# A change to a kernel

A Trainium2 kernel in raw Bass. Each change is traced through the code before it is run; then its result is given, and at the end why.

## The inputs

The reference program's inputs, by name, type and shape:

~~~text
x: float32 [2, 1024, 256]
cond_256: float32 [2, 64]
mask_SxS_bk1: bool [1024, 1024]
L0_cond_rms_w: float32 [256]
L0_cond_wg_W: float32 [256, 8]
L0_cond_wg_b: float32 [8]
L0_cond_gg_W: float32 [64, 8]
L0_cond_gg_b: float32 [8]
L0_cond_W1: float32 [8, 256, 512]
L0_cond_b1: float32 [8, 512]
L0_cond_W2: float32 [8, 512, 512]
L0_cond_b2: float32 [8, 512]
L0_cond_W3: float32 [8, 512, 256]
L0_cond_b3: float32 [8, 256]
L0_attn_Wqkv: float32 [256, 768]
L0_attn_bqkv: float32 [768]
L0_attn_Wg: float32 [256, 682]
L0_attn_bg: float32 [682]
L0_attn_Wu: float32 [256, 682]
L0_attn_bu: float32 [682]
L0_attn_Wd: float32 [682, 256]
L0_attn_bd: float32 [256]
L0_attn_g1: float32 [256]
L0_attn_b1: float32 [256]
L0_attn_g2: float32 [256]
L0_attn_b2: float32 [256]
L0_cond2_Wq: float32 [256, 256]
L0_cond2_Wk: float32 [256, 256]
L0_cond2_Wv: float32 [256, 256]
L0_cond2_Wo: float32 [256, 256]
L0_cond2_rms_scale: float32 [256]
L0_cond2_Wc: float32 [512, 64]
L0_cond2_bc: float32 [512]
L0_ffn_gate_w: float32 [16, 256]
L0_ffn_w_gate: float32 [16, 256, 128]
L0_ffn_w_up: float32 [16, 256, 128]
L0_ffn_w_down: float32 [16, 128, 256]
L0_ffn_sw_gate: float32 [256, 128]
L0_ffn_sw_up: float32 [256, 128]
L0_ffn_sw_down: float32 [128, 256]
~~~

## The kernel

This version passes the check below. Parts that the changes do not touch are left out, as marked.

~~~python
from contextlib import ExitStack
import concourse.bass as bass
from concourse import mybir
ALU = mybir.AluOpType
ACT = mybir.ActivationFunctionType
F32 = mybir.dt.float32
F32R = mybir.dt.float32r
BF16 = mybir.dt.bfloat16
I32 = mybir.dt.int32
U32 = mybir.dt.uint32
U8 = mybir.dt.uint8
AX = mybir.AxisListType
P = 128
GT = 512
ET = 256
PASSES = ((0, 0), (0, 1), (1, 0))
# ... lines 17 to 19 left out
        self.eng, self.sem, self.base, self.k = eng, sem, 0, 0
    def on(self, eng):
        self.eng = eng
        return self
    def link(self, ins):
        self.k += 1
        ins.then_inc(self.sem, 1)
        self.eng.wait_ge(self.sem, self.base + self.k)
def adaln_block(nc, d, out):
    T, D = d["x"].shape
    B = d["cond"].shape[0]
    S = T // B
    C = d["cond"].shape[1]
    NT, KC, G = T // P, D // P, T // GT
    TG = GT // P
    NB = NT // B
    E1, _, M1 = d["W1"].shape
    MC = M1 // P
# ... lines 38 to 40 left out
    E2, _, H2 = d["w_gate"].shape
    HD = 16
    NH = D // HD
    HC = NH // KC
    VW = HD + 2
    LW = D + 2
    QT = S // P
    with ExitStack() as ctx:
        def sem(name):
            return ctx.enter_context(nc.semaphore(name))
        def sb(name, shape, dt=F32):
            return ctx.enter_context(nc.sbuf_tensor(name, shape, dt))
        psum = ctx.enter_context(nc.psum_tensor("psum", [P, 8, GT], F32))
        ps = [psum[:, i, :] for i in range(8)]
        ident = sb("ident", [P, P])
        act_hi = sb("act_hi", [P, KC, T], F32R)
        act_lo = sb("act_lo", [P, KC, T], F32R)
        actT = (act_hi, act_lo)
        y = sb("y", [P, NT, D])
        TILES = 2 * T // ET + 2 * (E1 - 2) + 2
        LONG = (TILES + T // ET) * ET
        x_rows = nc.dram_tensor("x_rows", [LONG, D], F32, kind="Internal").ap()
        y_rows = nc.dram_tensor("y_rows", [LONG, D], F32, kind="Internal").ap()
        top2 = sb("top2", [P, NT, 8])
        place = sb("place", [P, NT, 2], U32)
        tiles = sb("tiles", [P, 3, E1], I32)
        dve_chain = Chain(None, sem("dve_chain"))
        turned, hi_done, lo_done = sem("tr_turned"), sem("tr_hi"), sem("tr_lo")
        turns_done = [0]
# ... lines 70 to 75 left out
                def _(pe):
                    for u in range(KC * G):
                        k, g = u % KC, u // KC
                        if u >= 4:
                            pe.wait_ge(lo_done, n0 + u - 3)
                        for j in range(TG):
                            t = pe.transpose(ps[u % 4][:, j * P:(j + 1) * P],
                                             src[:, g * TG + j, k * P:(k + 1) * P], ident[:, :])
                        t.then_inc(turned, 1)
                @block.scalar
                def _(act):
                    for u in range(KC * G):
                        k, g = u % KC, u // KC
                        act.wait_ge(turned, n0 + u + 1)
                        act.activation(act_hi[:, k, g * GT:(g + 1) * GT], ps[u % 4][:, :],
                                       ACT.Copy).then_inc(hi_done, 1)
                @block.vector
                def _(dve):
                    for u in range(KC * G):
                        k, g = u % KC, u // KC
                        sl = slice(g * GT, (g + 1) * GT)
                        dve.wait_ge(hi_done, n0 + u + 1)
                        dve.tensor_tensor(act_lo[:, k, sl], ps[u % 4][:, :], act_hi[:, k, sl],
                                          ALU.subtract).then_inc(lo_done, 1)
        def norm_rows(chain, act_req, act_ack, n_done, var_ap, tmp, eps, scale=1.0):
# ... lines 101 to 113 left out
                def sbl(name, shape, dt=F32):
                    return st.enter_context(nc.sbuf_tensor(name, shape, dt))
# ... lines 116 to 291 left out
        def stage_experts1():
            win, wsp = [sem(f"e1_win{n}") for n in range(3)], sem("e1_wsplit")
# ... lines 294 to 305 left out
            with ExitStack() as st:
                def sbl(name, shape, dt=F32):
                    return st.enter_context(nc.sbuf_tensor(name, shape, dt))
# ... lines 309 to 315 left out
                rawb, bias = sbl("e1_rawb", [P, 2, MC]), sbl("e1_bias", [P, 2, 2, MC])
                rawb3, bias3 = sbl("e1_rawb3", [P, D]), sbl("e1_bias3", [P, 2, D])
                block = st.enter_context(nc.Block())
                def experts(eng, between, step):
                    def turn(t, last):
                        for par in range(2):
                            e = bass.ds(2 * t + par, 1)
                            count = eng.value_load(tiles[0:1, 0, e], min_val=2, max_val=T // ET)
                            first = eng.value_load(tiles[0:1, 1, e], min_val=0, max_val=TILES - 3)
# ... lines 325 to 332 left out
                    first = eng.value_load(tiles[0:1, 1, E1 - 1:E1], min_val=0, max_val=TILES - 3)
# ... lines 334 to 339 left out
                def _(sp):
                    def load_weights(e):
                        for n, (name, (o, o_end, c)) in enumerate(zip(("W1", "W2", "W3"), PARTS)):
                            src = d[name].rearrange("e (c p) n -> p e c n", p=P)[:, bass.ds(e, 1), :, :]
# ... lines 344 to 369 left out
                def _(pe):
# ... lines 371 to 377 left out
                    def hidden(wt, o, kc, src, n, half):
                        for m in range(MC):
# ... lines 380 to 382 left out
                            bank = ps[c // 2][:, (c % 2) * ET:(c % 2 + 1) * ET]
# ... lines 384 to 412 left out
                def _(act):
# ... lines 414 to 418 left out
                    def step(n, par, par3, at):
# ... lines 420 to 422 left out
                        for c in range(CH):
# ... lines 424 to 428 left out
                            act.activation(u[:, c // 2, c % 2, :], ps[c // 2][:, (c % 2) * ET:(c % 2 + 1) * ET],
                                           ACT.Relu, bias=bias[:, par, c // MC, c % MC:c % MC + 1]).then_inc(evac, 1)
# ... lines 431 to 434 left out
                def _(pool):
# ... lines 436 to 442 left out
                    first = pool.value_load(tiles[0:1, 1, E1 - 1:E1], min_val=0, max_val=TILES - 3)
                    with pool.Fori(first + count + 1, LONG // ET) as n:
                        pool.dma_start(rows(y_rows, n), tile4(nobody)).then_inc(unused, 16)
                    def step(n, par, par3, _):
                        for c in range(CP):
# ... lines 448 to 450 left out
                            pool.tensor_tensor(h[1][:, k:k + 2, :], u[:, c, :, :], h[0][:, k:k + 2, :],
                                               ALU.subtract).then_inc(h_s, 1)
# ... lines 453 to 457 left out
                def _(dve):
# ... lines 459 to 461 left out
                    def split_weights(par, e, n):
# ... lines 463 to 469 left out
                        dve.tensor_tensor(w[par][1][:, o:o_end], raw[:, o:o_end], w[par][0][:, o:o_end],
                                          ALU.subtract).then_inc(wsp, 1)
                    def rows_lo(n):
                        dve.wait_ge(xhi, n + 1)
                        dve.tensor_tensor(xs[1][:, :, :], ps[5][:, :].rearrange("p (k t) -> p k t", k=KC),
                                          xs[0][:, :, :], ALU.subtract).then_inc(xsp, 1)
                    def hi(n, c):
                        h = (h1, h2)[c // (CP // 2)]
                        k = 2 * (c % (CP // 2))
                        dve.wait_ge(evac, (n + 1) * CH + 2 * c + 2)
                        dve.tensor_copy(h[0][:, k:k + 2, :], u[:, c, :, :]).then_inc(h_hi, 1)
                    def output(n, par3):
                        dve.wait_ge(o_ps, n + 1)
                        dve.wait_ge(stored, (n + 1) * 16)
                        dve.tensor_tensor(yo[:, :, :], ps[4][:, :].rearrange("p (j d) -> p j d", j=TT),
                                          bias3[:, par3, :].unsqueeze(1).to_broadcast([P, TT, D]),
                                          ALU.add).then_inc(o_add, 1)
                    def step(n, par, par3, at):
                        def next_weights(part):
                            if at is not None and not (at[2] and at[1]):
                                if part == 0:
                                    ch.base, ch.k = before + (2 * at[0] + at[1]) * 5, 0
                                split_weights(1 - par, 2 * at[0] + at[1] + 1, part)
                        for c in range(CP // 2):
                            hi(n, c)
                        next_weights(0)
                        output(n, par3)
                        rows_lo(n + 1)
                        next_weights(1)
                        for c in range(CP // 2, CP):
                            hi(n, c)
                        next_weights(2)
                    for n in range(3):
                        split_weights(0, 0, n)
                    before = ch.k
                    rows_lo(0)
# ... lines 506 to 607 stand in the diff
                        pool.memset(kt_s[p_][0][:, 2 * D:2 * D + 2].bitcast(F32), 0.0).then_inc(ones, 1)
                        pool.memset(kt_s[p_][1][:, 2 * D:2 * D + 2].bitcast(F32), 0.0).then_inc(ones, 1)
# ... lines 610 to 654 stand in the diff
                last = dve.bn_stats(stats[:, i, :], src[:, i, :])
            ch.link(last)
            for i in range(NT):
                last = dve.bn_aggr(mv[:, i, :], stats[:, i, :])
            ch.link(last)
            norm_rows(ch, req, ack, n_done, mv[:, :, 1], rstd[:, :], eps)
            for i in range(NT):
                last = dve.tensor_scalar(src[:, i, :], src[:, i, :], mv[:, i, 0:1], rstd[:, i:i + 1],
                                         ALU.subtract, ALU.mult)
            ch.link(last)
# ... lines 665 to 709 stand in the diff
            h32d, ops, used = sem("ff_h32"), sem("ff_ops"), sem("ff_used")
            req, ack, gin = sem("ff_req"), sem("ff_ack"), sem("ff_gin")
            padded = sem("ff_padded")
            with ExitStack() as st:
                def sbl(name, shape, dt=F32):
                    return st.enter_context(nc.sbuf_tensor(name, shape, dt))
                raw = sbl("ff_raw", [P, KC, F])
                wg = [sbl(f"ff_wg{h}", [P, KC, FC * P], F32R) for h in "hl"]
                wu = [sbl(f"ff_wu{h}", [P, KC, FC * P], F32R) for h in "hl"]
                wd = [sbl(f"ff_wd{h}", [P, FC, D], F32R) for h in "hl"]
                bg, bu = sbl("ff_bg", [P, FC]), sbl("ff_bu", [P, FC])
                sl_sb, h32 = sbl("ff_silusb", [P, 2, GT]), sbl("ff_h32sb", [P, 2, GT])
                hh = [sbl(f"ff_h{h}", [P, FC, GT], F32R) for h in "hl"]
                gb = sbl("ff_gb", [P, 3, D])
                stats, mv, rstd = sbl("ff_stats", [P, NT, 6]), sbl("ff_mv", [P, NT, 2]), sbl("ff_rstd", [P, NT])
                block = st.enter_context(nc.Block())
                @block.sync
                def _(sp):
                    sp.wait_ge(padded, 2)
                    sp.dma_start(raw[:, :, :], d["Wg"].rearrange("(k p) n -> p k n", p=P)).then_inc(w_in, 16)
                    for v, s_ in ((bg, "bg"), (bu, "bu")):
                        sp.dma_start(v[:, 0:FC - 1], d[s_ + "_cols"]).then_inc(gin, 16)
                        sp.dma_start(v[0:FR, FC - 1:FC], d[s_][(FC - 1) * P:F].rearrange("(p a) -> p a", a=1), allow_slow_non_contiguous=True).then_inc(gin, 16)
                    for n, name in enumerate(("g2", "be2", "bd")):
                        sp.dma_start(gb[:, n, :], d[name].partition_broadcast(P)).then_inc(gin, 16)
                    sp.wait_ge(wsp, 1)
                    sp.dma_start(raw[:, :, :], d["Wu"].rearrange("(k p) n -> p k n", p=P)).then_inc(w_in, 16)
                    sp.wait_ge(wsp, 2)
                    rawd = raw[:, :, :].rearrange("p k n -> p (k n)")
                    sp.dma_start(rawd[:, 0:(FC - 1) * D].rearrange("p (c n) -> p c n", n=D),
                                 d["Wd"][0:(FC - 1) * P].rearrange("(c p) n -> p c n", p=P)).then_inc(w_in, 16)
                    sp.wait_ge(wsp, 3)
                    sp.dma_start(rawd[0:FR, 0:D], d["Wd"][(FC - 1) * P:F]).then_inc(w_in, 16)
                @block.tensor
                def _(pe):
                    def up(s):
                        g, m = s // FC, s % FC
                        for v, (wt, bank) in enumerate(((wg, ps[s % 2]), (wu, ps[2 + s % 2]))):
                            if s == 0:
                                pe.wait_ge(wsp, v + 1)
# ... lines 750 to 756 left out
                    def down(g):
                        if g == 0:
                            pe.wait_ge(wsp, 4)
# ... lines 760 to 776 left out
                def _(act):
                    act.wait_ge(gin, 16 * 7)
                    for s in range(G * FC):
# ... lines 780 to 783 left out
                        act.activation(sl_sb[:, s % 2, :], ps[s % 2][:, :], ACT.Silu,
                                       bias=bg[:, m:m + 1]).then_inc(sil, 1)
# ... lines 786 to 788 left out
                def _(pool):
                    pool.memset(bg[:, FC - 1:FC], 0.0).then_inc(padded, 1)
                    pool.memset(bu[:, FC - 1:FC], 0.0).then_inc(padded, 1)
                    for s in range(G * FC):
                        m = s % FC
                        pool.wait_ge(hhi, s + 1)
                        pool.tensor_tensor(hh[1][:, m, :], h32[:, s % 2, :], hh[0][:, m, :],
                                           ALU.subtract).then_inc(hsp, 1)
# ... lines 797 to 840 left out
        def stage_residual():
            xin, radd = [sem(f"re_x{g}") for g in range(G)], sem("re_add")
            with ExitStack() as st:
# ... lines 844 to 846 left out
                def _(sp):
                    for g in range(G):
                        sp.dma_start(xk[:, g * TG:(g + 1) * TG, :], x_tok[:, g * TG:(g + 1) * TG, :]).then_inc(xin[g], 16)
                @block.vector
                def _(dve):
                    for g in range(G):
                        sl = slice(g * TG, (g + 1) * TG)
                        dve.wait_ge(xin[g], 16)
                        dve.tensor_tensor(y[:, sl, :], y[:, sl, :], xk[:, sl, :], ALU.add).then_inc(radd, 1)
        def stage_project(kT, v_tok, n_live, live_at, mbias, pen, onesb, identb):
            w_in, wsp = sem("pj_win"), sem("pj_wsplit")
            qps, qhi, qlo, vps, vev = (sem(f"pj_{x}") for x in ("qps", "qhi", "qlo", "vps", "vev"))
            m_in, cnt_in, cnt_ps, mready, cset = (sem(f"pj_{x}") for x in ("min", "cntin", "cntps", "mready", "cset"))
            with ExitStack() as st:
                def sbl(name, shape, dt=F32):
                    return st.enter_context(nc.sbuf_tensor(name, shape, dt))
# ... lines 863 to 867 left out
                cnt, rc, keys = sbl("pj_cnt", [P, QT]), sbl("pj_rc", [P, QT]), sbl("pj_keys", [P, QT])
# ... lines 869 to 873 left out
                def _(sp):
                    for n, name in enumerate(("WqT", "WkT", "WvT")):
                        sp.dma_start(raw[:, n, :, :], d[name].rearrange("(k p) n -> p k n", p=P)).then_inc(w_in, 16)
                    sp.dma_start(m32[:, :, :], d["mask"].rearrange("(q p) t -> p q t", p=P)).then_inc(m_in, 16)
                @block.gpsimd
                def _(pool):
                    pool.memset(one[:, :], 1.0).then_inc(cset, 1)
                    pool.iota(rank[:, :], pattern=[[1, QT]], base=0, channel_multiplier=0,
                              allow_small_or_imprecise_dtypes=True).then_inc(cset, 1)
# ... lines 883 to 909 left out
                def _(act):
                    for u in range(2 * KC * G):
                        m, g = u // G % KC, u % G
                        dst = (qp, kT)[u // (KC * G)][0]
                        act.wait_ge(qps, u + 1)
                        act.activation(dst[:, m, g * GT:(g + 1) * GT], ps[u % 4][:, :], ACT.Copy).then_inc(qhi, 1)
                    for i in range(NT):
                        act.wait_ge(vps, i + 1)
                        act.activation(v_tok[:, i, :], ps[4 + i % 3][:, 0:D], ACT.Copy).then_inc(vev, 1)
                @block.vector
                def _(dve):
# ... lines 921 to 924 left out
                    for u in range(2 * KC * G):
                        m, g = u // G % KC, u % G
                        hi, lo = (qp, kT)[u // (KC * G)]
# ... lines 928 to 955 left out
        def stage_attention(kT, v_tok, n_live, live_at, mbias, pen, identb):
# ... lines 957 to 960 left out
            with ExitStack() as st:
                def sbl(name, shape, dt=F32):
                    return st.enter_context(nc.sbuf_tensor(name, shape, dt))
# ... lines 964 to 1109 left out
                def _(dve):
# ... lines 1111 to 1114 left out
                    LAG = 4
# ... lines 1116 to 1165 left out
                def sbl(name, shape, dt=F32):
                    return st.enter_context(nc.sbuf_tensor(name, shape, dt))
# ... lines 1168 to 1177 left out
                def _(sp):
                    sp.dma_start(raw[:, :, :], d["WoT"].rearrange("(k p) n -> p k n", p=P)).then_inc(w_in, 16)
                    sp.dma_start(wc[:, :], d["WcT"]).then_inc(cin, 16)
                    sp.dma_start(cT[:, :], d["condT"]).then_inc(cin, 16)
                    sp.dma_start(bc[:, :], d["bc"].partition_broadcast(P)).then_inc(cin, 16)
                    sp.dma_start(rs[:, :], d["rms_scale"].partition_broadcast(P)).then_inc(cin, 16)
# ... lines 1184 to 1232 left out
        def stage_gate2(xc, comb):
            names = ("gin", "sq", "gate_rows", "gps", "gsp", "lps", "ein", "eout", "isq", "iroot")
            gin, sq, r1, gps, gsp, lps, ein, eout, isq, iroot = (sem(f"g2_{x}") for x in names)
            with ExitStack() as st:
                def sbl(name, shape, dt=F32):
                    return st.enter_context(nc.sbuf_tensor(name, shape, dt))
# ... lines 1239 to 1246 left out
                def _(sp):
                    sp.dma_start(gw[:, :], d["gate_w"]).then_inc(gin, 16)
# ... lines 1249 to 1306 left out
        def stage_experts2(comb):
            names = ("wsp", "dve", "hps", "sil", "h32", "hhi", "hsp", "ops", "used", "out")
            win = [sem(f"e2_win{n}") for n in range(2)]
            wsp, dch, hps, sil, h32d, hhi, hsp, ops, used, stored = (sem(f"e2_{x}") for x in names)
            LAG = 2
# ... lines 1312 to 1316 left out
            with ExitStack() as st:
                def sbl(name, shape, dt=F32):
                    return st.enter_context(nc.sbuf_tensor(name, shape, dt))
# ... lines 1320 to 1325 left out
                def _(sp):
                    def load(e, slot):
                        for name, o, c, n in (("w_gate", 0, KC, H2), ("w_up", OU, KC, H2), ("w_down", OD, 1, D)):
                            src = d[name].rearrange("e (c p) n -> p e c n", p=P)[:, bass.ds(e, 1), :, :]
# ... lines 1330 to 1399 left out
                def _(pool):
                    def body(s, step, *_):
                        if s is None:
                            return
                        pool.wait_ge(hhi, step + 1)
                        pool.tensor_tensor(hh[1][:, s % HS, :], h32[:, s % 2, :], hh[0][:, s % HS, :],
                                           ALU.subtract).then_inc(hsp, 1)
                    hidden_steps(pool, body)
                @block.vector
                def _(dve):
                    dve.nop().then_inc(h32d, 2)
                    dve.nop().then_inc(used, 4)
                    def split(par, loads, ch):
                        dve.wait_ge(win[par], 48 * loads)
                        ch.link(dve.tensor_copy(w[par][0][:, :], raw[:, par, :]))
                        dve.tensor_tensor(w[par][1][:, :], raw[:, par, :], w[par][0][:, :], ALU.subtract).then_inc(wsp, 1)
# ... lines 1416 to 1418 left out
                    def body(s, step, out_s, t, last_turn):
                        if s is not None:
# ... lines 1421 to 1424 left out
                            dve.tensor_tensor(h32[:, s % 2, :], ps[2 + s % 2][:, :], sl_sb[:, s % 2, :],
                                              ALU.mult).then_inc(h32d, 1)
                            dve.wait_ge(h32d, step + 3)
                            dve.tensor_copy(hh[0][:, s % HS, :], h32[:, s % 2, :]).then_inc(hhi, 1)
                        if out_s is not None:
                            g = out_s % G
                            first = (step - LAG) * TG
                            for j in range(TG):
                                i = g * TG + j
                                dve.wait_ge(ops, first + j + 1)
                                dve.wait_ge(used, first + 1)
                                dve.scalar_tensor_tensor(out=y[:, i, :], in0=ps[4 + j][:, 0:D],
                                                         scalar=comb[:, i, bass.ds(2 * t + out_s // G, 1)],
                                                         in1=y[:, i, :], op0=ALU.mult, op1=ALU.add).then_inc(used, 1)
                            if g == G - 1 and s is not None:
                                par = out_s // G
                                if not (last_turn and par):
                                    chains[par].base, chains[par].k = t + 1, 0
                                    split(par, t + 2, chains[par])
# ... lines 1444 to 1455 stand in the diff
        v_tok = sb("v_tok", [P, NT, D])
        with ExitStack() as st:
            def sbm(name, shape, dt=F32):
                return st.enter_context(nc.sbuf_tensor(name, shape, dt))
            kT = [sbm(f"kT{h}", [P, KC, T], F32R) for h in "hl"]
            mbias = sbm("mbias", [P, QT, S], BF16)
            n_live, live_at = sbm("n_live", [P, 1], I32), sbm("live_at", [P, 8], I32)
            pen, identb = sbm("pen", [P, QT]), sbm("identb", [P, P], BF16)
            stage_project(kT, v_tok, n_live, live_at, mbias, pen, None, identb)
            stage_attention(kT, v_tok, n_live, live_at, mbias, pen, identb)
        transpose_stage(v_tok)
        comb = sb("comb", [P, NT, E2 + 1])
# ... lines 1468 to 1509 left out
~~~

## The check

Each version is built for the chip and then run in the instruction-level simulator with its race detector on. The run must end, and the outputs must be finite and agree with the reference within bounds. A version can fail by a data race, a semaphore race, a deadlock, NaN or inf, wrong values, a read of memory that it has not written, or a refusal by the build. The simulator fills memory that was never written with NaN and refuses most reads of bytes that still belong to an earlier tile.

## Change 1, to the kernel above

~~~diff
--- before.py
+++ after.py
@@ -506,102 +506,196 @@
                     dve.wait_ge(zeroed, 5)
                     n = experts(dve, lambda *_: None, step)
                     output(n, 1)
-        def stage_combine():
-            gathered, added = [sem(f"co_in{g}") for g in range(G)], sem("co_add")
-            with ExitStack() as st:
-                two = st.enter_context(nc.sbuf_tensor("co_two", [P, NT, 2, D], F32))
-                block = st.enter_context(nc.Block())
-                @block.gpsimd
-                def _(pool):
-                    for i in range(NT):
-                        for n in range(2):
-                            pool.indirect_dma_start(
-                                out=two[:, i, n, :], out_offset=None, in_=y_rows,
-                                in_offset=bass.IndirectOffsetOnAxis(ap=place[:, i, n:n + 1], axis=0))\
-                                .then_inc(gathered[i // TG], 16)
-                @block.vector
-                def _(dve):
-                    for g in range(G):
-                        dve.wait_ge(gathered[g], 16 * 2 * TG)
-                        for i in range(g * TG, (g + 1) * TG):
-                            dve.tensor_scalar(y[:, i, :], two[:, i, 0, :], top2[:, i, 0:1], None,
-                                              ALU.mult).then_inc(added, 1)
-                        dve.wait_ge(added, (g + 1) * TG)
-                        for i in range(g * TG, (g + 1) * TG):
-                            dve.scalar_tensor_tensor(out=y[:, i, :], in0=two[:, i, 1, :], scalar=top2[:, i, 1:2],
-                                                     in1=y[:, i, :], op0=ALU.mult, op1=ALU.add)
         def weights_split(dve, ch, pairs, done):
             for raw, hi, lo in pairs:
                 ch.link(dve.tensor_copy(hi, raw))
                 dve.tensor_tensor(lo, raw, hi, ALU.subtract).then_inc(done, 1)
-        def stage_linear_attention():
-            kvh = [ctx.enter_context(nc.sbuf_tensor(f"la_kv{h}", [P, B, KC, LW], F32R)) for h in "hl"]
-            w_in, wsp = sem("la_win"), sem("la_wsplit")
-            qps, qu, qm, qe = sem("la_qps"), sem("la_qu"), sem("la_qm"), sem("la_qe")
-            kps, kt, ke, ks = sem("la_kps"), sem("la_kt"), sem("la_ke"), sem("la_ks")
-            kvps, kvs, ones = sem("la_kvps"), sem("la_kvs"), sem("la_ones")
+        def norm_root(chain, req, var_ap, tmp, eps, scale=1.0):
+            chain.eng.tensor_scalar(tmp, var_ap, scale, eps, ALU.mult, ALU.add).then_inc(req, 1)
+        def stage_linear_attention(qp):
+            gathered = [sem(f"la_in{g}") for g in range(G)]
+            w_in, wsp, ones, gin = sem("la_win"), sem("la_wsplit"), sem("la_ones"), sem("la_gin")
+            half, summed = sem("la_half"), sem("la_summed")
+            qps, qact, qsum, qhi = sem("la_qps"), sem("la_qact"), sem("la_qsum"), sem("la_qhi")
+            kps, kt, ke, ksum, khi = sem("la_kps"), sem("la_kt"), sem("la_ke"), sem("la_ksum"), sem("la_khi")
+            qlo, klo = [sem(f"la_qlo{n}") for n in range(2)], [sem(f"la_klo{n}") for n in range(2)]
+            kvps, kvdone, nps, nuse = sem("la_kvps"), sem("la_kvdone"), sem("la_nps"), sem("la_nuse")
+            rreq, root, normed = sem("la_rreq"), sem("la_root"), sem("la_normed")
+            n0 = turns_done[0]
+            turns_done[0] += 2 * KC * G
             with ExitStack() as st:
                 def sbl(name, shape, dt=F32):
                     return st.enter_context(nc.sbuf_tensor(name, shape, dt))
+                two = sbl("la_two", [P, NT, 2, D])
                 raw = sbl("la_raw", [P, KC, 3 * D])
                 w = [sbl(f"la_w{h}", [P, KC, 3 * D], F32R) for h in "hl"]
                 bq, bkv = sbl("la_bq", [P, KC]), sbl("la_bkv", [P, 2 * D])
-                qu_sb, qe_sb = sbl("la_qusb", [P, 2, GT]), sbl("la_qesb", [P, 2, GT])
-                kv32, kme = sbl("la_kv32", [P, 2, 2 * D]), sbl("la_kme", [P, 2, D])
+                qe_sb, qr_sb = sbl("la_qesb", [P, 2, GT]), sbl("la_qrsb", [P, 2, GT])
+                KS = 3
+                kv32, ke_sb = sbl("la_kv32", [P, KS, 2 * D]), sbl("la_kesb", [P, KS, D])
                 kt_s = [[sbl(f"la_kt{p}{h}", [P, 2 * D + 2], F32R) for h in "hl"] for p in range(2)]
+                kvh = [sbl(f"la_kv{h}", [P, B, KC, LW], F32R) for h in "hl"]
+                den = sbl("la_den", [P, NT])
+                stats, mv, rstd = sbl("la_stats", [P, NT, 6]), sbl("la_mv", [P, NT, 2]), sbl("la_rstd", [P, NT])
+                gb = sbl("la_gb", [P, 2, D])
                 block = st.enter_context(nc.Block())
                 NQ = KC * G
+                OL = NB // TG
+                KLAG = 2
+                order = []
+                for i in range(-1, NT):
+                    if i == -1:
+                        order += [("t", k) for k in range(KC)]
+                    elif i % TG == 0:
+                        order += [("q", i // TG * KC + k) for k in range(KC)]
+                    if i >= 0 and i % TG == 1 and i // TG + 1 < G:
+                        order += [("t", (i // TG + 1) * KC + k) for k in range(KC)]
+                    if i >= NT - TG:
+                        order += [("o", (i - NT + TG) * 2 + k) for k in range(2)]
+                order += [("o", NB + k) for k in range(NB)] + [("r", k) for k in range(NQ)]
+                assert B == 2 and NB == 2 * TG
+                bank_of = {u: ps[(0, 1, 2, 7)[n % 4]] for n, u in enumerate(order)}
+                before = {u: order[n - 4] for n, u in enumerate(order) if n >= 4}
+                def low_parts(eng, sems, n, total):
+                    eng.wait_ge(sems[n // (total // 2)], n % (total // 2) + 1)
+                def query_lo(eng, n):
+                    m, sl = split_at(n)
+                    eng.wait_ge(qhi, n + 1)
+                    eng.tensor_tensor(qp[1][:, m, sl], qr_sb[:, n % 2, :], qp[0][:, m, sl],
+                                      ALU.subtract).then_inc(qlo[n // (NQ // 2)], 1)
+                def keys_lo(eng, i):
+                    eng.wait_ge(khi, i + 1)
+                    eng.tensor_tensor(kt_s[i % 2][1][:, 0:2 * D], kv32[:, i % KS, :], kt_s[i % 2][0][:, 0:2 * D],
+                                      ALU.subtract).then_inc(klo[i // (NT // 2)], 1)
                 @block.sync
                 def _(sp):
                     sp.dma_start(raw[:, :, :], d["Wqkv"].rearrange("(k p) n -> p k n", p=P)).then_inc(w_in, 16)
                     sp.dma_start(bq[:, :], d["bq_cols"]).then_inc(w_in, 16)
                     sp.dma_start(bkv[:, :], d["bqkv"][D:3 * D].partition_broadcast(P)).then_inc(w_in, 16)
+                    for n, name in enumerate(("g1", "be1")):
+                        sp.dma_start(gb[:, n, :], d[name].partition_broadcast(P)).then_inc(gin, 16)
                 @block.tensor
                 def _(pe):
-                    pe.wait_ge(wsp, 1)
-                    for n in range(NQ):
-                        m, g = n % KC, n // KC
-                        if n >= 2:
-                            pe.wait_ge(qu, n - 1)
-                        for i, (k, (a, b)) in enumerate((k, p) for k in range(KC) for p in PASSES):
-                            last = pe.matmul(ps[n % 2][:, :], w[a][:, k, m * P:(m + 1) * P],
-                                             actT[b][:, k, g * GT:(g + 1) * GT], start=i == 0, stop=i == 3 * KC - 1)
-                        last.then_inc(qps, 1)
+                    def take(u):
+                        if u in before:
+                            kind, n = before[u]
+                            if kind in "tr":
+                                pe.wait_ge(lo_done, n0 + n + 1 + (NQ if kind == "r" else 0))
+                            elif kind == "q":
+                                pe.wait_ge(qact, n + 1)
+                            else:
+                                pe.wait_ge(nuse, n + 1)
+                        return bank_of[u]
+                    def turn(kind, g):
+                        pe.wait_ge((summed, normed)[kind == "r"], g + 1)
+                        for k in range(KC):
+                            bank = take((kind, g * KC + k))
+                            for j in range(TG):
+                                last = pe.transpose(bank[:, j * P:(j + 1) * P],
+                                                    y[:, g * TG + j, k * P:(k + 1) * P], ident[:, :])
+                            last.then_inc(turned, 1)
+                    def query(g):
+                        pe.wait_ge(lo_done, n0 + (g + 1) * KC)
+                        for m in range(KC):
+                            bank = take(("q", g * KC + m))
+                            for i, (k, (a, b)) in enumerate((k, p) for k in range(KC) for p in PASSES):
+                                last = pe.matmul(bank, w[a][:, k, m * P:(m + 1) * P],
+                                                 actT[b][:, k, g * GT:(g + 1) * GT], start=i == 0, stop=i == 3 * KC - 1)
+                            last.then_inc(qps, 1)
                     def project(i):
                         if i >= 2:
                             pe.wait_ge(kt, i - 1)
                         for n, (k, (a, b)) in enumerate((k, p) for k in range(KC) for p in PASSES):
-                            last = pe.matmul(ps[2 + i % 2][:, :], actT[a][:, k, i * P:(i + 1) * P],
+                            last = pe.matmul(ps[3 + i % 2], actT[a][:, k, i * P:(i + 1) * P],
                                              w[b][:, k, D:3 * D], start=n == 0, stop=n == 3 * KC - 1)
                         last.then_inc(kps, 1)
-                    project(0)
-                    for i in range(NT):
-                        if i + 1 < NT:
-                            project(i + 1)
-                        pe.wait_ge(ks, i + 1)
-                        b0, first, fin = i // NB, i % NB == 0, i % NB == NB - 1
+                    def keys_values(i):
+                        low_parts(pe, klo, i, NT)
+                        b, first, fin = i // NB, i % NB == 0, i % NB == NB - 1
                         if i == 0:
                             pe.wait_ge(ones, 6)
+                        if b and first:
+                            pe.wait_ge(kvdone, b)
                         for c in range(KC):
-                            for n, (a, b) in enumerate(PASSES):
-                                last = pe.matmul(ps[4 + 2 * (b0 % 2) + c][:, 0:LW], kt_s[i % 2][a][:, c * P:(c + 1) * P],
-                                                 kt_s[i % 2][b][:, D:D + LW], start=first and n == 0,
+                            for n, (p_, q_) in enumerate(PASSES):
+                                last = pe.matmul(ps[5 + c][:, 0:LW], kt_s[i % 2][p_][:, c * P:(c + 1) * P],
+                                                 kt_s[i % 2][q_][:, D:D + LW], start=first and n == 0,
                                                  stop=fin and n == 2)
                         last.then_inc(kvps, 1)
+                    def output(i):
+                        if i % NB == 0:
+                            pe.wait_ge(kvdone, i // NB + 1)
+                            low_parts(pe, qlo, (i // NB + 1) * OL * KC - 1, NQ)
+                        bank = take(("o", i))
+                        for n, (c, (a, b)) in enumerate((c, p) for c in range(KC) for p in PASSES):
+                            last = pe.matmul(bank[:, 0:LW], qp[a][:, c, i * P:(i + 1) * P],
+                                             kvh[b][:, i // NB, c, :], start=n == 0, stop=n == 3 * KC - 1)
+                        last.then_inc(nps, 1)
+                    turn("t", 0)
+                    pe.wait_ge(wsp, 1)
+                    for i in range(NT):
+                        if i % TG == 0:
+                            query(i // TG)
+                        project(i)
+                        if i >= KLAG:
+                            keys_values(i - KLAG)
+                        if i % TG == 1 and i // TG + 1 < G:
+                            turn("t", i // TG + 1)
+                        if i >= NT - TG:
+                            for k in range(2):
+                                output((i - NT + TG) * 2 + k)
+                    for i in range(NT - KLAG, NT):
+                        keys_values(i)
+                    for i in range(NB, NT):
+                        output(i)
+                    for g in range(G):
+                        turn("r", g)
+                def turned_bank(n):
+                    return bank_of[("t", n) if n < NQ else ("r", n - NQ)]
+                def split_at(n):
+                    return n % KC, slice(n // KC % G * GT, (n // KC % G + 1) * GT)
                 @block.scalar
                 def _(act):
-                    act.wait_ge(w_in, 48)
-                    for n in range(NQ):
+                    def halves(g):
+                        act.wait_ge(gathered[g], 16 * 2 * TG)
+                        for i in range(g * TG, (g + 1) * TG):
+                            act.activation(y[:, i, :], two[:, i, 0, :], ACT.Copy, scale=top2[:, i, 0:1]).then_inc(half, 1)
+                    def hi(n):
+                        k, sl = split_at(n)
+                        act.wait_ge(turned, n0 + n + 1)
+                        act.activation(act_hi[:, k, sl], turned_bank(n), ACT.Copy).then_inc(hi_done, 1)
+                    def query(n):
                         act.wait_ge(qps, n + 1)
                         if n >= 2:
-                            act.wait_ge(qe, n - 1)
-                        act.activation(qu_sb[:, n % 2, :], ps[n % 2][:, :], ACT.Identity,
-                                       bias=bq[:, n % KC:n % KC + 1]).then_inc(qu, 1)
-                        act.wait_ge(qm, 2 * n + 1)
-                        act.activation(qe_sb[:, n % 2, :], qe_sb[:, n % 2, :], ACT.Exp).then_inc(qm, 1)
-                    for i in range(NT):
-                        act.wait_ge(ke, 2 * i + 1)
-                        act.activation(kme[:, i % 2, :], kme[:, i % 2, :], ACT.Exp).then_inc(ke, 1)
+                            low_parts(act, qlo, n - 2, NQ)
+                        act.activation(qe_sb[:, n % 2, :], bank_of["q", n], ACT.Exp,
+                                       bias=bq[:, n % KC:n % KC + 1])
+                        act.activation(qr_sb[:, n % 2, :], bank_of["q", n], ACT.Relu,
+                                       bias=bq[:, n % KC:n % KC + 1]).then_inc(qact, 1)
+                    def keys(i):
+                        act.wait_ge(kt, i + 1)
+                        if i >= KS:
+                            act.wait_ge(ksum, i - KS + 1)
+                        act.activation(ke_sb[:, i % KS, :], kv32[:, i % KS, 0:D], ACT.Exp).then_inc(ke, 1)
+                    act.wait_ge(w_in, 48)
+                    halves(0)
+                    for k in range(KC):
+                        hi(k)
+                    for i in range(NT):
+                        g = i // TG
+                        if i % TG == 0:
+                            for k in range(KC):
+                                query(g * KC + k)
+                        keys(i)
+                        if i % TG == 1 and g + 1 < G:
+                            halves(g + 1)
+                            for k in range(KC):
+                                hi((g + 1) * KC + k)
+                    for g in range(G):
+                        act.wait_ge(rreq, g + 1)
+                        act.activation(rstd[:, g * TG:(g + 1) * TG], rstd[:, g * TG:(g + 1) * TG], ACT.Sqrt).then_inc(root, 1)
+                    for k in range(NQ):
+                        hi(NQ + k)
                 @block.gpsimd
                 def _(pool):
                     for p_ in range(2):
@@ -610,45 +704,132 @@
                     pool.wait_ge(ones, 4)
                     for p_ in range(2):
                         pool.memset(kt_s[p_][0][:, 2 * D:2 * D + 1].bitcast(F32), 1.0).then_inc(ones, 1)
+                    for i in range(NT):
+                        for n in range(2):
+                            pool.indirect_dma_start(
+                                out=two[:, i, n, :], out_offset=None, in_=y_rows,
+                                in_offset=bass.IndirectOffsetOnAxis(ap=place[:, i, n:n + 1], axis=0))\
+                                .then_inc(gathered[i // TG], 16)
+                    for i in range(NT // 2, NT):
+                        if i % TG == 0:
+                            for n in range(i // TG * KC, (i // TG + 1) * KC):
+                                query_lo(pool, n)
+                        keys_lo(pool, i)
                 @block.vector
                 def _(dve):
                     ch = dve_chain.on(dve)
+                    def combine(g):
+                        dve.wait_ge(half, (g + 1) * TG)
+                        for i in range(g * TG, (g + 1) * TG):
+                            last = dve.scalar_tensor_tensor(out=y[:, i, :], in0=two[:, i, 1, :], scalar=top2[:, i, 1:2],
+                                                            in1=y[:, i, :], op0=ALU.mult, op1=ALU.add)
+                        last.then_inc(summed, 1)
+                    def lo(n):
+                        k, sl = split_at(n)
+                        dve.wait_ge(hi_done, n0 + n + 1)
+                        dve.tensor_tensor(act_lo[:, k, sl], turned_bank(n), act_hi[:, k, sl],
+                                          ALU.subtract).then_inc(lo_done, 1)
+                    def query(n):
+                        m, sl = split_at(n)
+                        dve.wait_ge(qact, n + 1)
+                        dve.scalar_tensor_tensor(out=qr_sb[:, n % 2, :], in0=qe_sb[:, n % 2, :], scalar=1.0,
+                                                 in1=qr_sb[:, n % 2, :], op0=ALU.min, op1=ALU.add).then_inc(qsum, 1)
+                        dve.wait_ge(qsum, n + 1)
+                        dve.tensor_copy(qp[0][:, m, sl], qr_sb[:, n % 2, :]).then_inc(qhi, 1)
+                        if n < NQ // 2:
+                            query_lo(dve, n)
+                    def bias(i):
+                        dve.wait_ge(kps, i + 1)
+                        if i >= KS:
+                            low_parts(dve, klo, i - KS, NT)
+                        dve.tensor_tensor(kv32[:, i % KS, :], ps[3 + i % 2], bkv[:, :], ALU.add).then_inc(kt, 1)
+                    def keys(i):
+                        s_ = i % KS
+                        dve.wait_ge(ke, i + 1)
+                        ch.link(dve.tensor_scalar(kv32[:, s_, 0:D], kv32[:, s_, 0:D], 0.0, None, ALU.max))
+                        dve.scalar_tensor_tensor(out=kv32[:, s_, 0:D], in0=ke_sb[:, s_, :], scalar=1.0,
+                                                 in1=kv32[:, s_, 0:D], op0=ALU.min, op1=ALU.add).then_inc(ksum, 1)
+                        dve.wait_ge(ksum, i + 1)
+                        if i >= 2:
+                            dve.wait_ge(kvps, i - 1)
+                        dve.tensor_copy(kt_s[i % 2][0][:, 0:2 * D], kv32[:, s_, :]).then_inc(khi, 1)
+                        if i < NT // 2:
+                            keys_lo(dve, i)
+                    def finish(b):
+                        dve.wait_ge(kvps, (b + 1) * NB)
+                        for c in range(KC):
+                            ch.link(dve.tensor_copy(kvh[0][:, b, c, :], ps[5 + c][:, 0:LW]))
+                            last = dve.tensor_tensor(kvh[1][:, b, c, :], ps[5 + c][:, 0:LW], kvh[0][:, b, c, :], ALU.subtract)
+                        last.then_inc(kvdone, 1)
+                    def output(i):
+                        bank = bank_of["o", i]
+                        dve.wait_ge(nps, i + 1)
+                        ch.link(dve.tensor_scalar(den[:, i:i + 1], bank[:, D:D + 1], 1e-6, None, ALU.add))
+                        ch.link(dve.reciprocal(den[:, i:i + 1], den[:, i:i + 1]))
+                        dve.scalar_tensor_tensor(out=y[:, i, :], in0=bank[:, 0:D], scalar=den[:, i:i + 1],
+                                                 in1=y[:, i, :], op0=ALU.mult, op1=ALU.add).then_inc(nuse, 1)
+                        dve.wait_ge(nuse, i + 1)
+                        ch.link(dve.bn_stats(stats[:, i, :], y[:, i, :]))
+                        ch.link(dve.bn_aggr(mv[:, i, :], stats[:, i, :]))
+                        if i % TG == TG - 1:
+                            sl = slice(i + 1 - TG, i + 1)
+                            norm_root(ch, rreq, mv[:, sl, 1], rstd[:, sl], 1e-5)
+                    def norm(g):
+                        norm_group(ch, y, g, mv, rstd, gb, root, g + 1).then_inc(normed, 1)
                     dve.wait_ge(w_in, 48)
                     weights_split(dve, ch, [(raw[:, :, :], w[0][:, :, :], w[1][:, :, :])], wsp)
-                    for n in range(NQ):
-                        m, g = n % KC, n // KC
-                        sl = slice(g * GT, (g + 1) * GT)
-                        dve.wait_ge(qu, n + 1)
-                        dve.tensor_scalar(qe_sb[:, n % 2, :], qu_sb[:, n % 2, :], 0.0, None, ALU.min).then_inc(qm, 1)
-                        dve.wait_ge(qm, 2 * n + 2)
-                        ch.link(dve.scalar_tensor_tensor(out=qu_sb[:, n % 2, :], in0=qu_sb[:, n % 2, :], scalar=0.0,
-                                                         in1=qe_sb[:, n % 2, :], op0=ALU.max, op1=ALU.add))
-                        ch.link(dve.tensor_copy(qp[0][:, m, sl], qu_sb[:, n % 2, :]))
-                        dve.tensor_tensor(qp[1][:, m, sl], qu_sb[:, n % 2, :], qp[0][:, m, sl],
-                                          ALU.subtract).then_inc(qe, 1)
-                        dve.wait_ge(qe, n + 1)
-                    for i in range(NT):
-                        s_ = i % 2
-                        dve.wait_ge(kps, i + 1)
-                        dve.tensor_tensor(kv32[:, s_, :], ps[2 + s_][:, :], bkv[:, :], ALU.add).then_inc(kt, 1)
-                        dve.wait_ge(kt, i + 1)
-                        dve.tensor_scalar(kme[:, s_, :], kv32[:, s_, 0:D], 0.0, None, ALU.min).then_inc(ke, 1)
-                        dve.wait_ge(ke, 2 * i + 2)
-                        ch.link(dve.scalar_tensor_tensor(out=kv32[:, s_, 0:D], in0=kv32[:, s_, 0:D], scalar=0.0,
-                                                         in1=kme[:, s_, :], op0=ALU.max, op1=ALU.add))
-                        if i >= 2:
-                            dve.wait_ge(kvps, i - 1)
-                        ch.link(dve.tensor_copy(kt_s[s_][0][:, 0:2 * D], kv32[:, s_, :]))
-                        dve.tensor_tensor(kt_s[s_][1][:, 0:2 * D], kv32[:, s_, :], kt_s[s_][0][:, 0:2 * D],
-                                          ALU.subtract).then_inc(ks, 1)
-                        dve.wait_ge(ks, i + 1)
-                    for b in range(B):
-                        dve.wait_ge(kvps, (b + 1) * NB)
-                        for c in range(KC):
-                            bank = ps[4 + 2 * (b % 2) + c][:, 0:LW]
-                            ch.link(dve.tensor_copy(kvh[0][:, b, c, :], bank))
-                            ch.link(dve.tensor_tensor(kvh[1][:, b, c, :], bank, kvh[0][:, b, c, :], ALU.subtract))
-            return kvh
+                    combine(0)
+                    for k in range(KC):
+                        lo(k)
+                    for i in range(NT):
+                        g = i // TG
+                        if i % TG == 0:
+                            for k in range(KC):
+                                query(g * KC + k)
+                        bias(i)
+                        if i == NB + KLAG:
+                            finish(0)
+                        if i:
+                            keys(i - 1)
+                        if i % TG == 1 and g + 1 < G:
+                            combine(g + 1)
+                            for k in range(KC):
+                                lo((g + 1) * KC + k)
+                        if i > NT - TG:
+                            for k in range(2):
+                                output((i - NT + TG - 1) * 2 + k)
+                    keys(NT - 1)
+                    for k in range(2):
+                        output(NB - 2 + k)
+                    finish(1)
+                    dve.wait_ge(gin, 32)
+                    for g in range(OL):
+                        norm(g)
+                    for i in range(NB, NT):
+                        output(i)
+                        if i % TG == TG - 1:
+                            for k in range(KC):
+                                lo(NQ + (i // TG - OL) * KC + k)
+                    for g in range(OL, G):
+                        norm(g)
+                    for k in range(OL * KC, NQ):
+                        lo(NQ + k)
+        def norm_group(ch, src, g, mv, rstd, gb, root, n_root, extra=None):
+            dve = ch.eng
+            sl = slice(g * TG, (g + 1) * TG)
+            dve.wait_ge(root, n_root)
+            ch.link(dve.reciprocal(rstd[:, sl], rstd[:, sl]))
+            for i in range(g * TG, (g + 1) * TG):
+                last = dve.tensor_scalar(src[:, i, :], src[:, i, :], mv[:, i, 0:1], rstd[:, i:i + 1],
+                                         ALU.subtract, ALU.mult)
+            ch.link(last)
+            row = lambda n: gb[:, n, :].unsqueeze(1).to_broadcast([P, TG, D])
+            ch.link(dve.tensor_tensor(src[:, sl, :], src[:, sl, :], row(0), ALU.mult))
+            last = dve.tensor_tensor(src[:, sl, :], src[:, sl, :], row(1), ALU.add)
+            if extra is not None:
+                ch.link(last)
+                last = dve.tensor_tensor(src[:, sl, :], src[:, sl, :], extra[:, sl, :], ALU.add)
+            return last
         def layer_norm(ch, dve, act_sems, src, stats, mv, rstd, gb, n_done, eps=1e-5):
             req, ack = act_sems
             for i in range(NT):
@@ -665,45 +846,6 @@
             for n, op in enumerate((ALU.mult, ALU.add)):
                 ch.link(dve.tensor_tensor(src[:, :, :], src[:, :, :],
                                           gb[:, n, :].unsqueeze(1).to_broadcast([P, NT, D]), op))
-        def stage_linear_out(kvh):
-            nps, nuse = sem("lo_ps"), sem("lo_used")
-            req, ack, gin = sem("lo_req"), sem("lo_ack"), sem("lo_gin")
-            with ExitStack() as st:
-                def sbl(name, shape, dt=F32):
-                    return st.enter_context(nc.sbuf_tensor(name, shape, dt))
-                den = sbl("lo_den", [P, NT])
-                stats, mv, rstd = sbl("lo_stats", [P, NT, 6]), sbl("lo_mv", [P, NT, 2]), sbl("lo_rstd", [P, NT])
-                gb = sbl("lo_gb", [P, 2, D])
-                block = st.enter_context(nc.Block())
-                @block.sync
-                def _(sp):
-                    for n, name in enumerate(("g1", "be1")):
-                        sp.dma_start(gb[:, n, :], d[name].partition_broadcast(P)).then_inc(gin, 16)
-                @block.tensor
-                def _(pe):
-                    for i in range(NT):
-                        if i >= 4:
-                            pe.wait_ge(nuse, i - 3)
-                        for n, (c, (a, b)) in enumerate((c, p) for c in range(KC) for p in PASSES):
-                            last = pe.matmul(ps[i % 4][:, 0:LW], qp[a][:, c, i * P:(i + 1) * P],
-                                             kvh[b][:, i // NB, c, :], start=n == 0, stop=n == 3 * KC - 1)
-                        last.then_inc(nps, 1)
-                @block.scalar
-                def _(act):
-                    act.wait_ge(req, 1)
-                    act.activation(rstd[:, :], rstd[:, :], ACT.Sqrt).then_inc(ack, 1)
-                @block.vector
-                def _(dve):
-                    ch = dve_chain.on(dve)
-                    for i in range(NT):
-                        dve.wait_ge(nps, i + 1)
-                        ch.link(dve.tensor_scalar(den[:, i:i + 1], ps[i % 4][:, D:D + 1], 1e-6, None, ALU.add))
-                        ch.link(dve.reciprocal(den[:, i:i + 1], den[:, i:i + 1]))
-                        dve.scalar_tensor_tensor(out=y[:, i, :], in0=ps[i % 4][:, 0:D], scalar=den[:, i:i + 1],
-                                                 in1=y[:, i, :], op0=ALU.mult, op1=ALU.add).then_inc(nuse, 1)
-                    dve.wait_ge(nuse, NT)
-                    dve.wait_ge(gin, 32)
-                    layer_norm(ch, dve, (req, ack), y, stats, mv, rstd, gb, 1)
         def stage_feed_forward():
             w_in, wsp = sem("ff_win"), sem("ff_wsplit")
             hps, sil, hsp, hhi = sem("ff_hps"), sem("ff_silu"), sem("ff_hsplit"), sem("ff_hhi")
@@ -1444,12 +1586,8 @@
                     hidden_steps(dve, body)
         stage_gate1()
         stage_experts1()
-        stage_combine()
         qp = [sb(f"qp{h}", [P, KC, T], F32R) for h in "hl"]
-        transpose_stage(y)
-        kvh = stage_linear_attention()
-        stage_linear_out(kvh)
-        transpose_stage(y)
+        stage_linear_attention(qp)
         stage_feed_forward()
         stage_residual()
         transpose_stage(y)
~~~

### Trace

1. Hunks in diff order.
   - `stage_combine` goes. Its gathers and weighted sum move into `stage_linear_attention`, under `gathered`, `half` and `summed`.
   - `norm_root` is new: it writes `rstd` and increments `rreq`.
   - `stage_linear_attention(qp)` gets new semaphores and a bank rotation over `ps[0,1,2,7]` (`order`, `bank_of`, `before`). `ps[3]` and `ps[4]` serve `project`, `ps[5]` and `ps[6]` serve keys times values.
   - PE, ACT, Pool and DVE streams are rewritten. Pool takes the low parts of the second half.
   - `norm_group` is new. `stage_linear_out` goes, and its output, norm and closing transpose move into the same block.
   - The driver drops `stage_combine`, `stage_linear_out` and two `transpose_stage(y)` calls.

2. Sizes. `assert B == 2 and NB == 2 * TG` with TG = 4 gives NB = 8, NT = 16, G = 4. `ps[3 + i % 2]` receives 2D = 512 columns, so D = 256 and KC = 2. Hence NQ = 8, OL = 2.

3. Space. Kept or new bytes per partition, in KiB: `act_hi` 16, `act_lo` 16, `y` 16, `qp` 32, `two` 32, `raw` 6, `w` 12, `bkv` 2, `qe_sb` and `qr_sb` 8, `kv32` 6, `ke_sb` 3, `kt_s` about 8, `kvh` about 8, `gb` 2. That is near 167 against the roughly 208 usable that the Trainium skill gives on its SBUF page. Unprinted tensors are not included, but the margin is wide.

4. Is `norm_group` or `split_at` used before it is defined? `norm_group` is bound when `adaln_block` runs, before the driver's calls. `split_at` precedes the ACT, Pool and DVE bodies, and the PE body uses neither `split_at` nor `turned_bank`. Names resolve.

5. Bank rotation. `order` runs t0 t1 q0 q1 t2 t3 q2 q3 t4 t5 q4 q5 t6 t7 q6 q7, then o0..o15, then r0..r7. The PE issues in that same order: i = 12 does `query(3)`, `project(12)`, `keys_values(10)`, `output(0)`, `output(1)`. Examples of `take`: t2 follows t0 and waits `lo_done` n0+1; o0 (index 16) follows t6 and waits n0+7; o4 follows o0 and waits `nuse` 1; r0 (index 32) follows o12 and waits `nuse` 13. Each wait names the bank's last reader, so reuse is ordered.

6. Gathers and sum. `gathered[g]` receives 8 DMAs of 16, and ACT waits for 128. ACT writes `y` with `half`; DVE waits `half` (g+1)*4 and increments `summed`; the PE transposes after `summed`. `y` has a writer before each first read.

7. Query path. ACT writes `qe_sb` and `qr_sb` slot n%2 after `low_parts(act, qlo, n - 2, NQ)`. For n = 6 that is `qlo[1]` ≥ 1, which only Pool increments; for n = 4 it is `qlo[0]` ≥ 3, which only DVE increments. One producer per semaphore removes the mixed-increment question. Pool operands here are all SBUF, as the Trainium skill's GPSIMD page requires.

8. Key path. `bias(i)` waits for the low part of i-3 before reusing `kv32[i % 3]`. `keys(i)` waits `kvps` i-1 before reusing `kt_s[i % 2]`. At i = 11, `bias(11)` waits `klo[1]` ≥ 1; Pool did `keys_lo(8)` after `keys(8)`, which DVE ran at i = 9. The slots are safe.

9. First half's finish. DVE at i = 10 runs `bias(10)`, then `finish(0)` waiting `kvps` 8. PE ran `keys_values(7)` at i = 9. PE's `keys_values(8)` waits `kvdone` 1 after `project(10)`, and `bias(10)` needs only that project from PE. No cycle there.

10. Outputs 0 to 7. PE issues o0,o1 at i = 12 and so on to o6,o7 at i = 15. DVE evacuates o0,o1 at i = 13, o2,o3 at 14, o4,o5 at 15, and o6,o7 after `keys(15)`. PE's o4 waits `nuse` 1 and o6 waits `nuse` 3, both met. Then `finish(1)` waits `kvps` 16, and PE issues `keys_values(14)` and `keys_values(15)` without a dependency on it. `rreq` reaches 2 through `output(3)` and `output(7)`, ACT gives `root` 2, and `norm(0)` and `norm(1)` pass, so `normed` is 2.

11. The tail: does DVE's interleaved `lo` have its producers available? DVE runs:
   `for i in range(NB, NT): output(i)` and, `if i % TG == TG - 1`, `lo(NQ + (i // TG - OL) * KC + k)`.
   At i = 8, 9, 10, 11 outputs complete, so `nuse` = 12 and `rreq` = 3. Now i = 11 has 11 % 4 = 3, so `lo(8)` is issued, with `dve.wait_ge(hi_done, n0 + n + 1)` = n0+9.

12. Who raises `hi_done` to n0+9? ACT's `hi(NQ + 0)`. Before it stands `for g in range(G): act.wait_ge(rreq, g + 1)`, up to `rreq` ≥ 4. The fourth `rreq` comes from `norm_root` inside DVE `output(15)`, which DVE issues after `lo(8)`. So ACT waits on DVE and DVE waits on ACT.

13. Could `hi_done` be supplied otherwise? `hi_done` counts n0 before the stage and gets 8 from `hi(0..7)`, so it stands at n0+8. `turns_done[0] += 2 * KC * G` agrees with 8 plus 8. No other increment appears in this block.

14. A second cycle stands in the same place. `hi(8)` also waits `turned` n0+9, from PE `turn("r", 0)`. PE finishes outputs through o15 (o15 needs `nuse` 12, which holds). It then calls `take(("r", 0))`, whose predecessor o12 demands `nuse` 13. That is DVE `output(12)`, again behind `lo(8)`. Each cycle is independent of timing.

15. `norm(2)`, `norm(3)` and the remaining `lo` calls follow the block and are never reached.

16. Weighing: steps 5 to 10 show no unordered access or unwritten read before the tail, and the build side shows no illegal operand. The stop of steps 11 to 14 is certain on every schedule, since it rests on program order of three queues. The forecast is a deadlock: DVE at `hi_done` ≥ n0+9, ACT at `rreq` ≥ 4, PE at `nuse` ≥ 13.

Verdict before the run: it deadlocks (chance of passing: 2 in 100).

### Result

The version deadlocked.

~~~text
DeadlockException: Deadlock detected!
simulate(): machine quiescent with 37 timeline(s) still parked — deadlock:
  core 0 I-3935: parked on SemWait { wait: SyncWait { sync_type: semaphore, id: 169, ant_name: Some("la_nuse"), wait_mode: sem_ge_imm, wait_value: Some(13), wait_reg: None }, receive_overhead_ns: 29 }
  core 0 I-4098: parked on SemWait { wait: SyncWait { sync_type: semaphore, id: 170, ant_name: Some("la_rreq"), wait_mode: sem_ge_imm, wait_value: Some(4), wait_reg: None }, receive_overhead_ns: 8 }
[cut]
~~~

## Trying a fix

Steps 11 to 14 found this fault. `la_rreq` at 4 is ACT's wait before `hi(NQ + 0)`, and `la_nuse` at 13 is PE's in `take(("r", 0))`. The message is cut, so DVE's wait at `lo(8)` is not shown.

~~~diff
--- before.py
+++ after.py
@@ -808,7 +808,6 @@
                     for i in range(NB, NT):
                         output(i)
-                        if i % TG == TG - 1:
-                            for k in range(KC):
-                                lo(NQ + (i // TG - OL) * KC + k)
+                    for k in range(OL * KC):
+                        lo(NQ + k)
                     for g in range(OL, G):
                         norm(g)
~~~

All sixteen outputs now precede `lo(8)`, so `nuse` reaches 16 and `rreq` reaches 4 without it. PE turns groups 0 and 1 on `normed` 2, and ACT can run `hi(8)` to `hi(11)`. The four moved calls then release the banks for r4 to r7, while `norm(2)` and `norm(3)` need only `root`. Counts and space stay the same. The remaining risk is a race in the new tail or in left-out lines, which the deadlock may have hidden. Chance of passing: 85 in 100.

The patched version passed the check.

The run confirms that moving `lo(8)` and `lo(9)` behind `output(12)` to `output(15)` removes the deadlock; the patched version was not run on a chip. The try speaks of four moved calls, but only these two change place in DVE's order: `lo(10)` and `lo(11)` came after `output(15)` before the patch too. The patch cures the fault and keeps the fused stage. It gives up DVE's placing of `lo(8)` and `lo(9)` between `output(11)` and `output(12)`, which could not work while `order` puts every r unit behind all the outputs or while ACT waits for all four roots before `hi(8)`; either alone closes a cycle.

## Why change 1 failed

The rule is in the code: each queue blocks at its own wait, so waits that close a cycle through program order stop on every schedule. Before the change, the closing `transpose_stage(y)` was a separate stage after `stage_linear_out`, so no output stood behind one of its `lo` waits.

A chip would hang too: the Trainium skill's page on debugging hangs lists unsatisfiable semaphore waits as a cause. That was not run.

The trace in hindsight. Steps 11 and 12 decided it by placing `lo(8)` before the fourth `rreq`, and step 14 found the PE cycle. Recounted, these hold: r0 has index 32 and predecessor o12, and o15 needs `nuse` 12. The patched version keeps both waits of PE and ACT; they are met because `output(12)` to `output(15)` now come before `lo(8)`. The stop does not depend on the size of step 13's starting value n0.

To carry over. When one stage is folded into another, list each engine's program order and check that every interleaved consumer's producers on the other engines, bank-reuse waits included, stand before any wait on work behind that consumer.
